# A change to a kernel

A Trainium2 kernel in raw Bass. Each change is traced through the code before it is run; then its result is given, and at the end why.

## The inputs

From the reference program:

~~~python
kernel_name = 'mk_gps_d1_gnn_r8_f2d083'
~~~

The reference program's inputs, by name, type and shape:

~~~text
x: float32 [6250, 256]
src: int32 [100000]
dst: int32 [100000]
edge_type_4: int32 [100000]
L0_gnn_edge_emb: float32 [4, 256]
L0_gnn_Wq: float32 [256, 256]
L0_gnn_bq: float32 [256]
L0_gnn_Wk: float32 [256, 256]
L0_gnn_bk: float32 [256]
L0_gnn_Wv: float32 [256, 256]
L0_gnn_bv: float32 [256]
L0_gnn_Ws: float32 [256, 256]
L0_gnn_bs: float32 [256]
L0_mix_w_qkv: float32 [256, 768]
L0_mix_b_qkv: float32 [768]
L0_mix_norm_g: float32 [256]
L0_mix_norm_b: float32 [256]
L0_mix_w_fc1: float32 [256, 768]
L0_mix_b_fc1: float32 [768]
L0_mix_w_fc2: float32 [768, 256]
L0_mix_b_fc2: float32 [256]
L0_ffn_Wr: float32 [256, 8]
L0_ffn_br: float32 [8]
L0_ffn_W1: float32 [8, 256, 256]
L0_ffn_b1: float32 [8, 256]
L0_ffn_g1: float32 [8, 256]
L0_ffn_be1: float32 [8, 256]
L0_ffn_m1: float32 [8, 256]
L0_ffn_v1: float32 [8, 256]
L0_ffn_W2: float32 [8, 256, 256]
L0_ffn_b2: float32 [8, 256]
L0_ffn_g2: float32 [8, 256]
L0_ffn_be2: float32 [8, 256]
L0_ffn_m2: float32 [8, 256]
L0_ffn_v2: float32 [8, 256]
L0_ffn_Wo: float32 [8, 256, 256]
L0_ffn_bo: float32 [8, 256]
~~~

## The kernel

This version passes the check below. Parts that the changes do not touch are left out, as marked.

~~~python
from contextlib import ExitStack
import concourse.bass as bass
from concourse import mybir
ALU = mybir.AluOpType
ACT = mybir.ActivationFunctionType
AX_X = mybir.AxisListType.X
F32 = mybir.dt.float32
BF16 = mybir.dt.bfloat16
F32R = mybir.dt.float32r
I32 = mybir.dt.int32
U32 = mybir.dt.uint32
P = 128
BIG_NEG = -1.0e30
# ... lines 14 to 16 left out
def gps_layer_kernel(nc, x, src, dst, etype, edge_emb, Wq, bq, Wk, bk, Wv, bv, Ws, bs,
# ... lines 18 to 22 left out
    H, C = 4, 64
# ... lines 24 to 31 left out
    AC = D + H
# ... lines 33 to 54 left out
    HG = G // 2
    NHF = 2 * NGR
    PIECES = 8
    NPOS = NW + HG
    X0 = NPOS * AC - NW * D
    SL = 2 * D + H
    KP = 16
# ... lines 62 to 64 left out
    LOT = (CELLS + 1) * AC
    CH = 8
    CS = CH * HG
    NCH = NHF // CH
    LAG = CH + 3
    WL = H * (CS + 1)
    SHIFT = 3
    U = 2 * KP
    TURNS = NHF // U
    LAST = NHF + LAG + 1
    assert NW % 7 == 0 and NW == NG * TG + 1 and NE == 8 and NHF % CH == 0 and KP % CH == 0 and U % PIECES == 0
    assert TURNS * U // PIECES == NG and (NG + 1) * PIECES + SHIFT < NHF and CS * H <= P
# ... lines 77 to 83 left out
    def row_cells(i):
        return range(AC * cell(i), AC * cell(i) + D), range(AC * cell(i) + D, AC * cell(i) + SL)
    for i in range(CELLS):
        for d in range(1, 2 * CELLS):
            new = range(AC * cell(i + d), AC * cell(i + d) + SL)
# ... lines 89 to 108 left out
    def dense(c, m):
        return m * (U // PIECES) + (c - SHIFT) // PIECES, (c - SHIFT) % PIECES
    FC1 = {3: (0, 1), 4: (2, 3), 5: (4, 5)}
    FC2 = {4: (0,), 5: (1,), 6: (2, 3), 7: (4, 5)}
    with ExitStack() as ctx:
# ... lines 114 to 116 left out
        def sem(name):
            if name not in sems:
                sems[name] = ctx.enter_context(nc.semaphore(name))
            return sems[name]
        nodes = sb("nodes", [P, NPOS * AC], F32)
        ident = sb("ident", [P, P], F32)
        iota_f = sb("iota_f", [P, P], F32)
        ones_row = sb("ones_row", [1, P], F32)
# ... lines 125 to 200 left out
        pen = [mid(f"pen{b}", [CS * H, P + 8], F32) for b in range(2)]
# ... lines 202 to 204 left out
        zeros = mid("zeros", [P, AC], BF16)
        open_f = mid("open_f", [P, H], F32)
        tab_box = mid("tab_box", [P, 3 * (WL + 2)], F32)
        alpha = [mid(f"alpha{b}", [P, CS * H], F32) for b in range(2)]
        ohT = [mid(f"ohT{b}", [P, HG * P], F32) for b in range(2)]
        relq = [mid(f"relq{b}", [P, HG * P], BF16) for b in range(4)]
        segF = mid("segF", [CS * H, P], F32)
        segB = mid("segB", [CS * H, P], F32)
        segD = mid("segD", [CS * H, P], F32)
# ... lines 214 to 234 left out
        FREE = HG * LOT + 2 * HG * P + AC // 2 + H + 3 * (WL + 2)
        assert 2 * WE == 4 * D + AN and 2 * WT <= HELD
        assert FREE <= 4 * WE + 8 * WT and 4 * WE + 9 * WT + 1024 <= FREE + 2 * CS * H + 2 * HG * P + 2 * HG * P
        f_zT = nodes[:, NW * AC:NW * AC + WT]
        assert WT <= (NPOS - NW) * AC
        ps = ctx.enter_context(nc.psum_tensor("ps", [P, 8 * 512], F32))
        wrow, slot_w, base_w = [row_box[32 * i:32 * i + 1, 0:n].bitcast(U32) for i, n in ((1, NSP), (2, NSP), (3, NHF))]
        WE2 = WL + 2
        tab = tab_box[0:1, :]
        links_row = row_box[0:1, 0:2 * WE2]
        run_f = row_box[0:1, 2 * WE2:3 * WE2]
        run_b = row_box[0:1, 3 * WE2:4 * WE2 + 2]
        carry = row_box[0:1, 4 * WE2 + 2:4 * WE2 + 2 + 2 * CS * H]
        open_m = row_box[0:1, 4 * WE2 + 2 + 2 * CS * H:4 * WE2 + 2 + 2 * CS * H + 2 * H]
        assert 4 * WE2 + 2 + 2 * CS * H + 2 * H <= NSP
        def bank(i, a=0, b=512):
# ... lines 251 to 335 left out
        def kvh(i):
            return ring[:, :].rearrange("p (g a) -> p g a", a=LOT)[:, :, AC * cell(i):AC * cell(i) + SL]
# ... lines 338 to 340 left out
        PS_AL = bank(0, AC, AC + P)
        PS_END = [bank(b, AC, AC + CS * H)[0:1, :] for b in (1, 3)]
        PS_ENDS = ps[0:1, 512:512 * 5].rearrange("p (a x) -> p a x", a=2)[:, :, AC:AC + CS * H]
        PS_CAR = bank(0, AC + P, AC + P + 2)
        PS_OPEN = bank(0, AC + P + 4, AC + P + 4 + H)
        PS_EX = bank(2, AC, AC + CS * H)
# ... lines 347 to 374 left out
        def nodes_of(g, n):
            return nodes[:, FSTART[g] * AC:(FSTART[g] + n) * AC].rearrange("p (t a) -> p t a", a=AC)
# ... lines 377 to 383 left out
        def _(sp):
# ... lines 385 to 448 left out
            sp.sem_inc(sem("stored"), CREDIT)
            def landed(t):
                sp.wait_ge(sem(f"tile_moves{t % 4}"), t // 4 * 48 + 48)
                sp.sem_inc(sem("stored"), 1)
# ... lines 453 to 473 left out
            def chunk_load(k, b):
                for h in range(H):
                    sp.dma_start(pen[b][h * CS:(h + 1) * CS, 0:P + 1], penD[ds(k * CS, CS), :]).then_inc(sem(f"chunk_in{b}"), 16)
            def tab_load(k):
                for a in range(3):
                    sp.dma_start(tab[:, WE2 * a + 1:WE2 * a + 1 + WL].rearrange("p (h s) -> p h s", h=H)[:, :, 0:CS],
                                 tabD[a:a + 1, ds(k * CS, CS)].unsqueeze(1).broadcast_to([1, H, CS])).then_inc(sem("tab_in"), 16)
# ... lines 481 to 491 left out
            def step(i, c, m):
# ... lines 493 to 496 left out
                if c % CH == 1 and (not known or i < NHF):
                    k = m * (U // CH) + c // CH
# ... lines 499 to 501 left out
                if c % CH == 4 and (not known or i < NHF):
                    k = m * (U // CH) + c // CH
# ... lines 504 to 508 left out
                if c % KP == 2 and (not known or KP <= i < NHF - KP):
                    b = c // KP
                    for h in range(KVS):
                        s_, seen = kv_seen(i - 3 - h)
                        sp.wait_ge(sem(s_), seen)
# ... lines 514 to 528 left out
            for i in range(NHF):
                step(i, i % U, i // U)
# ... lines 531 to 535 left out
            sp.wait_ge(sem("al_T"), NCH)
# ... lines 537 to 569 left out
        def _(pool):
# ... lines 571 to 574 left out
            pool.memset(ident[:, :], 0.0).then_inc(sem("ident"), 1)
            pool.wait_ge(sem("ident"), 1)
            pool.affine_select(out=ident[:, :], in_=ident[:, :], compare_op=ALU.not_equal, fill=1.0,
                               base=0, pattern=[[-1, P]], channel_multiplier=1).then_inc(sem("ident"), 1)
            pool.memset(ones[:, :], 1.0).then_inc(sem("iotas"), 1)
            pool.memset(ones_row[:, :], 1.0).then_inc(sem("iotas"), 1)
            pool.memset(nodes[:, 0:HG * AC], 0.0).then_inc(sem("acc_zero"), 1)
            pool.memset(links_row[:, :], BIG_NEG).then_inc(sem("acc_zero"), 1)
# ... lines 583 to 589 left out
            def moved(ins):
# ... lines 591 to 593 left out
                pool.sem_inc(sem("sort_seen"), 1)
# ... lines 595 to 616 left out
            _, unsorted = nc.values_load_multi_w_load_instructions(o_flag, engines=(pool.engine,), min_val=0, max_val=1)
# ... lines 618 to 666 left out
            pool.sem_inc(sem("edges_sorted"), 1)
# ... lines 668 to 683 left out
            settled(pool.memset(tabs[1].rearrange("p (k s) -> p k s", s=CS)[:, :, CS - 1:CS], 0.0))
            settled(pool.tensor_copy(tabs[2], joined))
            for t in tabs:
                settled(pool.tensor_scalar(t, t, -BIG_NEG, BIG_NEG, ALU.mult, ALU.add))
# ... lines 688 to 696 left out
            ck = lambda t: t[:, 0:NCH * CS].rearrange("p (k s) -> p k s", s=CS)[:, :, 0]
# ... lines 698 to 702 left out
            pool.sem_inc(sem("marks_made"), 1)
# ... lines 704 to 706 left out
            def gather(i, c, m):
# ... lines 708 to 713 left out
                if i == 2:
                    pool.memset(zeros[:, :], 0.0).then_inc(sem("pass_zero"), 1)
                    pool.memset(tab[:, :], BIG_NEG).then_inc(sem("pass_zero"), 1)
                pool.sem_inc(sem("begun"), 1)
# ... lines 718 to 721 left out
            for i in range(NHF):
                gather(i, i % U, i // U)
        @block.scalar
        def _(act):
            act.wait_ge(sem("ident"), 2)
            act.activation(pick, ident[:, :], ACT.Copy).then_inc(sem("steps_in"), 1)
            act.wait_ge(sem("hist_keys"), 1)
            act.activation(lo_rows, lo_f, ACT.Copy).then_inc(sem("steps_in"), 1)
# ... lines 730 to 744 left out
            act.activation(endF, ps[0:1, 0:NSP], ACT.Copy).then_inc(sem("ends_sb"), 1)
            act.activation(endL, ps[0:1, 1024:1024 + NSP], ACT.Copy).then_inc(sem("ends_sb"), 1)
            act.wait_ge(sem("hist_ps"), done(2 * HI3 - 1))
            act.activation(stepped, bank(4, 0, NK), ACT.Copy).then_inc(sem("ends_sb"), 1)
            act.sem_inc(sem("xs_in"), CREDIT)
            act.wait_ge(sem("w_in"), 224)
            act.activation(w_up, w_gnn, ACT.Copy).then_inc(sem("w_upper"), 1)
            def take_x(t, k):
                act.wait_ge(sem("gram_ps"), reuse(t, 2))
                act.activation(xs[k][:, 0:D], xnode(t), ACT.Copy).then_inc(sem("xs_in"), 1)
# ... lines 755 to 760 left out
            def turned(b):
# ... lines 762 to 765 left out
                act.activation(r4T[b % 2][:, 0:n], bank(2, 0, n)[0:3 * NTYPE, :], ACT.Copy).then_inc(sem("r4T_sb"), 1)
            def upper(b):
# ... lines 768 to 771 left out
                for i in range(NF):
                    last = act.activation(xU[b % 2][:, i * QW:i * QW + n], bank(i, 0, n), ACT.Copy)
# ... lines 774 to 786 left out
            def mix_turned(g, n):
                act.wait_ge(sem("m_T_ps"), g + 1)
                act.activation(halves(m_T[:, :], n), halves(bank(6), n), ACT.Copy).then_inc(sem("m_T_sb"), 1)
# ... lines 790 to 793 left out
                if p == 2:
                    act.wait_ge(sem("m_hT_ps"), g + 1)
                    for i in range(NF):
                        ins = act.activation(m_T[:, i * TG * P:i * TG * P + n * P], bank(6, i * TG * P, i * TG * P + n * P), ACT.Identity,
                                             bias=m_col[:, NF + i:NF + i + 1], scale=m_col[:, i:i + 1])
                    ins.then_inc(sem("m_hT_sb"), 1)
                if p in FC1:
                    for f in FC1[p]:
                        act.wait_ge(sem("fc1_ps"), g * (NM // 2) + (p - 2))
                        act.activation(m_gT[:, f * TG * P:f * TG * P + n * P], bank(6, f % 2 * TG * P, f % 2 * TG * P + n * P), ACT.Gelu,
                                       bias=m_col[:, 2 * NF + f:2 * NF + f + 1]).then_inc(sem("gelu"), 1)
                if p == 7 and nxt:
                    mix_turned(g + 1, nxt)
            def sum_keys(j):
                key = keys[j % 2]
                for g in range(HG):
                    ins = act.activation(key[:, g * P:(g + 1) * P], iota_f[:, :], ACT.Abs, bias=relC[:, ds(j * HG + g, 1)], scale=-1.0)
                ins.then_inc(sem("far_made"), 1)
                act.wait_ge(sem("far_made"), j + 1)
                act.activation(key[:, :], key[:, :], ACT.Relu, bias=1.0, scale=-1.0).then_inc(sem("sum_keys"), 1)
            def spread_weights(k):
                lots = ring[:, :].rearrange("p (g c a) -> p c g a", g=HG, a=AC)
                ex = PS_EX.rearrange("p (h n g) -> p n g h", h=H, g=HG)
                first = 0
                for u in range(1, CH + 1):
                    if u == CH or cell(k * CH + u) < cell(k * CH + u - 1):
                        at = cell(k * CH + first) + 1
                        ins = act.activation(lots[:, at:at + 4 * (u - first - 1) + 1:4, :, D - H:D], ex[:, first:u], ACT.Copy)
                        first = u
                ins.then_inc(sem("a_made"), 1)
            def new_windows(j):
                _, base = nc.values_load_multi_w_load_instructions(base_w[0:1, ds(j, 1)], engines=(act.engine,), min_val=0, max_val=NW - 1)
                act.wait_ge(sem("agg_ps"), j + 1)
                act.activation(nodes[:, ds(base[0] * AC + AC, (HG - 1) * AC)].rearrange("p (s a) -> p s a", s=HG - 1),
                               ps[:, 512:2048].rearrange("p (s a) -> p s a", s=HG - 1)[:, :, 0:AC], ACT.Copy).then_inc(sem("acc_copied"), 1)
            def step(i, c, m):
                known = isinstance(i, int)
                if not known or 0 <= i - LAG < NHF:
                    sum_keys(i - LAG)
                if c % CH == 3 and (not known or i >= LAG and i - LAG < NHF):
                    kk = m * (U // CH) + (c - LAG) // CH
                    act.wait_ge(sem("ex_T"), kk + 1)
                    if not known or i > LAG:
                        act.wait_ge(sem("agg_ps"), i - LAG)
# ... lines 838 to 843 stand in the diff
                    act.activation(open_m[:, 0:H], open_m[:, 0:H], ACT.Exp).then_inc(sem("open_ex"), 1)
                    act.wait_ge(sem("diff_made"), kk + 1)
                    act.activation(segD[:, :], segD[:, :], ACT.Exp).then_inc(sem("ex_made"), 1)
                g, p = dense(c, m)
                if not known or 0 <= g < NG:
                    mix(g, p, TG, 1 if known and g == NG - 1 else TG)
                elif g == NG:
                    mix(g, p, 1, 0)
            act.wait_ge(sem("acc_zero"), 1)
            mix_turned(0, TG)
            for i in range(LAST):
                step(i, i % U, i // U)
            for q in ("f_std", "f_T_sb", "f_exp", "f_wT_sb", "h1_sb", "h2_sb", "h1_up"):
                act.sem_inc(sem(q), CREDIT)
            act.wait_ge(sem("acc_made"), NHF)
            act.wait_ge(sem("e_var"), 1)
            for l in range(2):
                ins = act.activation(e_sc[l], e_sc[l], ACT.Sqrt)
            ins.then_inc(sem("e_std"), 1)
            def first_part(g, b, n, q):
                if q == 1:
                    act.wait_ge(sem("f_var"), done(g))
                    act.activation(f_rs[:, 0:n], f_rs[:, 0:n], ACT.Sqrt).then_inc(sem("f_std"), 1)
                if q == 3:
                    act.wait_ge(sem("f_T_ps"), done(g))
                    for i in range(NF):
                        o = slice(i * QW, i * QW + n * P)
                        act.activation(f_T[b][0][:, o], bank(6 + i, 0, n * P), ACT.Copy)
                        ins = act.activation(f_zT[:, o], bank(6 + i, 0, n * P), ACT.Copy)
                    ins.then_inc(sem("f_T_sb"), 1)
                if q == 5:
                    act.wait_ge(sem("f_sub"), done(g))
                    act.activation(f_lg[:, 0:n * NE], f_lg[:, 0:n * NE], ACT.Exp).then_inc(sem("f_exp"), 1)
                if q == 6:
                    act.wait_ge(sem("f_wT_ps"), done(g))
                    act.activation(f_wT3[:, 0:n * P], bank(6, 0, n * P)[0:3 * NE, :], ACT.Copy).then_inc(sem("f_wT_sb"), 1)
            def layer(l, u, e, n):
                s_ps, s_sb, s_lo = (("l1_ps", "h1_sb", "h1_lo"), ("l2_ps", "h2_sb", "h2_lo"))[l]
                act.wait_ge(sem(s_ps), done(u))
                act.wait_ge(sem(s_lo), reuse(u, 1))
                for m in range(NF):
                    ins = act.activation(f_whole[l][:, m * QW:m * QW + n * P], bank(2 * l + m, 0, n * P), ACT.Relu,
                                         bias=e_sh[l][:, e * NF + m:e * NF + m + 1], scale=e_sc[l][:, e * NF + m:e * NF + m + 1])
                ins.then_inc(sem(s_sb), 1)
                if l == 0:
                    act.wait_ge(sem(s_sb), done(u))
                    act.wait_ge(sem("l2_ps"), reuse(u, 1))
                    act.activation(spread(f_h[l][0], n), spread(f_whole[l], n), ACT.Copy).then_inc(sem("h1_up"), 1)
# ... lines 892 to 900 left out
            def upper(l):
                act.wait_ge(sem(f"layer_in{l}"), 16)
                act.activation(e_upper[l], e_w[l], ACT.Copy).then_inc(sem("e_upper"), 1)
# ... lines 904 to 919 left out
        def _(pe):
            for s in ("qk_ps", "gram_ps", "hist_ps", "f_T_ps", "lg_ps", "f_wT_ps", "bo_ps", "l1_ps", "l2_ps", "l3_ps"):
                pe.sem_inc(sem(s), CREDIT)
            pe.wait_ge(sem("iotas"), 6)
            pe.wait_ge(sem("ident"), 2)
            def turn(rowsrc, first):
                for b in range(NB):
                    last = pe.transpose(bank(first + b // 4, (b % 4) * P, (b % 4 + 1) * P), rowsrc[:, b * P:(b + 1) * P], ident[:, :])
# ... lines 928 to 979 left out
            for i, e in ((0, 0), (1, P - 1)):
                for b in range(NB):
                    last = pe.matmul(ps[0:1, 1024 * i + b * P:1024 * i + (b + 1) * P], keyR[:, b * P + e:b * P + e + 1], ident[:, :], start=True, stop=True)
# ... lines 983 to 995 left out
            pe.matmul(bank(5, 0, NHF + NCH), ones_row[:, :], marks, start=True, stop=True).then_inc(sem("early_ps"), 1)
# ... lines 997 to 1001 left out
            def turn_types(b):
                n = min(QT, NW - b * QT)
                for t in range(n):
                    last = pe.transpose(bank(2, t * P, (t + 1) * P)[0:3 * NTYPE, :],
                                        r4x[:, (b * QT + t) * 3 * NTYPE:(b * QT + t + 1) * 3 * NTYPE].bitcast(F32), ident[:, :])
                last.then_inc(sem("r4T_ps"), 1)
            def turn_x(b):
# ... lines 1009 to 1011 left out
                for i in range(NF):
                    for t in range(n):
                        pe.matmul(bank(i, t * P, (t + 1) * P), xnode(b * QT + t)[:, i * P:(i + 1) * P], ident[:, :],
# ... lines 1015 to 1030 left out
            def attend(r):
                pe.wait_ge(sem("att_sb"), r)
                at = lambda a, n: bank(3, a, a + n)
                if r == 1:
                    for i in range(2):
                        pe.transpose(at(i * P, P)[0:1, :], g_G[:, i, D:D + 1], ident[:, :])
# ... lines 1037 to 1048 left out
                if r == 4:
                    for a in range(2):
                        for i in range(2):
                            last = pe.transpose(at((2 * i + a) * P, P), w_mix[:, a, i * P:(i + 1) * P], ident[:, :])
                if r == 5:
                    for i in range(2):
                        pe.transpose(at(i * P, P), b_mix[:, i * P:(i + 1) * P], ident[:, :])
                    pe.wait_ge(sem("mix_in"), 48)
                    n_ = 2 * NF + NM
                    last = pe.transpose(at(2 * P, n_), a_row[0:n_, :], ident[0:n_, 0:n_])
                if r == 6:
                    pe.wait_ge(sem("a_made_bd"), 1)
                    for i in range(2):
                        last = pe.transpose(at(i * P, P), a_bd[:, i * P:(i + 1) * P], ident[:, :])
# ... lines 1063 to 1086 left out
            def mix_turn(g, n):
# ... lines 1088 to 1090 left out
                for t in range(n):
                    for i in range(NF):
                        last = pe.transpose(bank(6, i * TG * P + t * P, i * TG * P + (t + 1) * P), m_xn[:, t * D + i * P:t * D + (i + 1) * P], ident[:, :])
                last.then_inc(sem("m_T_ps"), 1)
            def mix(g, p, n, nxt):
                if p == 0:
                    pe.wait_ge(sem("m_T_sb"), g + 1)
                    if not isinstance(g, int) or g >= 1:
                        pe.wait_ge(sem("m_out"), g)
                    for t in range(n):
                        for i in range(NF):
                            last = pe.matmul(bank(7, t * D, (t + 1) * D), m_T[:, i * TG * P + t * P:i * TG * P + (t + 1) * P], w_qf[:, i, :], start=(i == 0), stop=(i == 1))
                    last.then_inc(sem("x1_ps"), 1)
                if p == 2:
                    pe.wait_ge(sem("m_z"), g + 1)
                    for t in range(n):
                        for i in range(NF):
                            last = pe.transpose(bank(6, i * TG * P + t * P, i * TG * P + (t + 1) * P), m_xn[:, t * D + i * P:t * D + (i + 1) * P], ident[:, :])
                    last.then_inc(sem("m_hT_ps"), 1)
                if p in FC1:
                    pe.wait_ge(sem("fc_in"), 32)
                    pe.wait_ge(sem("m_hT_sb"), g + 1)
                    if p > 3:
                        pe.wait_ge(sem("gelu"), g * NM + 2 * (p - 3))
                    for f in FC1[p]:
                        for i in range(NF):
                            last = pe.matmul(bank(6, f % 2 * TG * P, f % 2 * TG * P + n * P), w_f1[:, i, f * P:(f + 1) * P], m_T[:, i * TG * P:i * TG * P + n * P], start=(i == 0), stop=(i == 1))
                    last.then_inc(sem("fc1_ps"), 1)
                if p in FC2:
                    pe.wait_ge(sem("gelu"), g * NM + (FC2[p][-1] + 1))
                    pe.wait_ge(sem("m_var"), g + 1)
                    for t in range(n):
                        for f in FC2[p]:
                            last = pe.matmul(bank(7, t * D, (t + 1) * D), m_gT[:, f * TG * P + t * P:f * TG * P + (t + 1) * P], w_f2[:, f, :],
                                             start=(f == 0 and t == 0), stop=(f == NM - 1), skip_group_check=True)
                    if p == 7:
                        last.then_inc(sem("fc2_ps"), 1)
                if p == 7 and nxt:
                    mix_turn(g + 1, nxt)
            IN_RANGE = "the table was held to the range where it was made"
            def windows_of(i):
                return nc.values_load_multi_w_load_instructions(wrow[0:1, ds(i * HG, HG)], engines=(pe.engine,), min_val=0, max_val=NW - 1,
                                                                skip_runtime_bounds_check_because=IN_RANGE)[1]
            def places_of(j):
                return nc.values_load_multi_w_load_instructions(slot_w[0:1, ds(j * HG + 1, HG - 1)], engines=(pe.engine,), min_val=0, max_val=HG - 1,
                                                                skip_runtime_bounds_check_because=IN_RANGE)[1]
            def spread_q(i, c, win):
                pe.wait_ge(sem("ohT_made"), i + 1)
                if not isinstance(i, int) or i >= 1:
                    pe.wait_ge(sem("prod_made"), i)
# ... lines 1141 to 1149 stand in the diff
                    to = ps[:, ds(place[g - 1] * 512, AC)] if g else bank(0, 0, AC)
                    last = pe.matmul(to, keys[j % 2][:, g * P:(g + 1) * P], kvh(j)[:, g, D:SL], start=(g == 0), stop=False, skip_group_check=True)
                last.then_inc(sem("agg_ps"), 1)
# ... lines 1153 to 1158 stand in the diff
                elif g == NG:
# ... lines 1160 to 1198 stand in the diff
            mix_turn(0, TG)
            spread_q(1, 1, windows_of(1))
            for i in range(LAST):
                step(i, i % U, i // U)
            pe.wait_ge(sem("exp_in"), 240)
            pe.wait_ge(sem("acc_made"), NHF)
            pe.wait_ge(sem("acc_copied"), NHF)
            for l in range(2):
                last = pe.transpose(bank(2, l * 80, (l + 1) * 80), e_prow[l][0:80, :], ident[0:80, 0:80])
            last.then_inc(sem("par_turn"), 1)
            def first_part(g, b, n, q):
                if q == 3:
                    pe.wait_ge(sem("f_z_made"), done(g))
                    pe.wait_ge(sem("y_init"), reuse(g, 1))
                    for t in range(n):
                        for i in range(NF):
                            last = pe.transpose(bank(6 + i, t * P, (t + 1) * P), f_z[:, t * D + i * P:t * D + (i + 1) * P], ident[:, :])
                    last.then_inc(sem("f_T_ps"), 1)
                if q == 4:
                    pe.wait_ge(sem("f_T_sb"), done(g))
                    for t in range(n):
                        for i in range(NF):
                            last = pe.matmul(bank(7, t * NE, (t + 1) * NE), f_zT[:, i * QW + t * P:i * QW + (t + 1) * P], e_wr[:, i, :], start=(i == 0), stop=(i == 1))
                    last.then_inc(sem("lg_ps"), 1)
                if q == 6:
                    pe.wait_ge(sem("f_w_made"), done(g))
                    for t in range(n):
                        last = pe.transpose(bank(6, t * P, (t + 1) * P)[0:3 * NE, :], f_w3[:, t * 3 * NE:(t + 1) * 3 * NE].bitcast(F32), ident[:, :])
                    last.then_inc(sem("f_wT_ps"), 1)
                if q == 7:
                    pe.wait_ge(sem("f_wT_sb"), done(g))
                    pe.wait_ge(sem("e_ready"), 3)
                    for t in range(n):
                        last = pe.matmul(ps[:, 6 * 512 + t * D:6 * 512 + (t + 1) * D], f_wT3[:, t * P:(t + 1) * P], e_bo3[:, :], start=True, stop=True)
                    last.then_inc(sem("bo_ps"), 1)
            PASSES = ((0, 0), (0, 1), (1, 0))
            def layer(l, u, e, b, g, n):
                s_ps, s_sb, src_ = (("l1_ps", "h1_sb", f_T[b]), ("l2_ps", "h2_sb", f_h[0]))[l]
                if l == 1:
                    pe.wait_ge(sem("h1_lo"), done(u))
                elif e == 0:
                    pe.wait_ge(sem("f_T_lo"), done(g))
                pe.wait_ge(sem(s_sb), reuse(u, 1))
# ... lines 1242 to 1282 left out
        def _(dve):
            for s in ("oneh", "qk_sb", "f_var", "f_z_made", "f_sub", "f_w_made", "y_init", "y_made", "f_T_lo", "h1_lo", "h2_lo", "h2_up"):
                dve.sem_inc(sem(s), CREDIT)
# ... lines 1286 to 1313 left out
            dve.sem_inc(sem("hist_keys"), 1)
            dve.wait_ge(sem("ident"), 2)
            dve.tensor_copy(swap[:, 0:G], ident[:, 0:G])
            dve.tensor_tensor(swap[:, G:P], ident[:, G:P], ident[:, 0:P - G], ALU.subtract)
            dve.tensor_scalar(fall, iota_f[0:1, :], -1.0, 0.5, ALU.mult, ALU.add)
            dve.memset(ones_b, 1.0).then_inc(sem("steps_in"), 1)
            dve.tensor_tensor(unstep[:, 0:P - 1], ident[:, 0:P - 1], ident[:, 1:P], ALU.subtract)
            link(dve.tensor_tensor(unstep[:, P - 1:P], ident[:, P - 1:P], ident[:, 0:1], ALU.add))
# ... lines 1322 to 1366 left out
            dve.sem_inc(sem("prep_made"), 1)
# ... lines 1368 to 1397 left out
            dve.sem_inc(sem("tables_made"), 1)
# ... lines 1399 to 1403 left out
            dve.tensor_scalar(penA, penA, BIG_NEG, None, ALU.mult).then_inc(sem("tables_made"), 1)
# ... lines 1405 to 1436 left out
            def evacuate(t):
                k, s = t % 2, t % 4
                dve.wait_ge(sem("qk_ps"), done(t))
                dve.scalar_tensor_tensor(out=nodes[:, ds(t * AC + HG * AC, D)], in0=bank(4 + k, 0, D), scalar=1.0 / C ** 0.5, in1=b_gnn[:, 0:D], op0=ALU.mult, op1=ALU.add)
# ... lines 1441 to 1454 left out
            def attended(r):
# ... lines 1456 to 1480 left out
                if r == 7:
                    qf = bank(3).rearrange("p (a d) -> p a d", a=2)
                    for a in range(2):
                        dve.tensor_tensor(w_qf[:, a, a * P:(a + 1) * P], qf[:, a, a * P:(a + 1) * P], ident[:, :], ALU.add)
# ... lines 1485 to 1509 left out
            def chained(name, base):
                state = [0]
                def add(ins):
                    state[0] += 1
                    ins.then_inc(sem(name), 1)
                    dve.wait_ge(sem(name), base + state[0])
                return add, state
            def mix(g, p, n):
                go, state = chained("mchain", g * 6 + {0: 0, 1: 3, 3: 4, 4: 5}.get(p, 6))
                three = lambda t: t[:, 0:n * D].rearrange("p (t d) -> p t d", d=D)
                brow = lambda row: row.unsqueeze(1).broadcast_to([P, n, D])
                if p == 0:
                    dve.wait_ge(sem("x1_ps"), g + 1)
                    go(dve.tensor_tensor(three(m_x1), three(bank(7)), brow(b_qf[:, :]), ALU.add))
                    for t in range(n):
                        ins = dve.bn_stats(m_st[:, t * 6:(t + 1) * 6], m_x1[:, t * D:(t + 1) * D])
                    go(ins)
                    dve.memset(spare[:, 1:2], 0.0)
                    for t in range(n):
                        ins = dve.bn_aggr(m_mv[:, t * 2:(t + 1) * 2], m_st[:, t * 6:(t + 1) * 6])
                    go(ins)
                    dve.tensor_scalar(m_rs[:, 0:n], m_mv[:, 0:2 * n].rearrange("p (t c) -> p c t", c=2)[:, 1, :], EPS, None, ALU.add).then_inc(sem("m_var"), 1)
                if p == 1:
                    dve.wait_ge(sem("m_std"), g + 1)
                    go(dve.reciprocal(m_rs[:, 0:n], m_rs[:, 0:n]))
                    for t in range(n):
                        ins = dve.tensor_scalar(m_xn[:, t * D:(t + 1) * D], m_x1[:, t * D:(t + 1) * D], m_mv[:, 2 * t:2 * t + 1], m_rs[:, t:t + 1], ALU.subtract, ALU.mult)
                    ins.then_inc(sem("m_z"), 1)
                if p == 3:
                    dve.wait_ge(sem("m_sx_in"), g * 16 + 16)
                    go(dve.tensor_tensor(m_sx[:, 0:n * D], m_sx[:, 0:n * D], m_x1[:, 0:n * D], ALU.add))
                if p == 4:
                    go(dve.tensor_tensor(three(m_sx), three(m_sx), brow(b_out[:, :]), ALU.add))
                if p == 7:
                    mix_out(g, n)
            def mix_out(g, n):
                dve.wait_ge(sem("fc2_ps"), g + 1)
                dve.tensor_tensor(m_sx[:, 0:n * D], bank(7, 0, n * D), m_sx[:, 0:n * D], ALU.add).then_inc(sem("m_out"), 1)
            def row_one_hots(i, c, m):
                dve.wait_ge(sem(f"relq_in{c % 4}"), m * (U // 4 * 16) + (c // 4 * 16 + 16))
                if not isinstance(i, int) or i >= 2:
                    dve.wait_ge(sem("qg_ps"), i - 1)
                dve.tensor_scalar(ohT[c % 2][:, :], relq[c % 4][:, :], iota_p[:, 0:1], None, ALU.is_equal).then_inc(sem("ohT_made"), 1)
            def products(i, c, m):
                s_, seen = kv_seen(i)
                dve.wait_ge(sem(s_), seen)
                dve.wait_ge(sem("qg_ps"), i + 1)
                k = kvh(i)[:, :, 0:D]
                dve.tensor_tensor(k, k, ps[:, 2048:3072].rearrange("p (g d) -> p g d", g=HG), ALU.mult).then_inc(sem("prod_made"), 1)
            def scores(i, c, k):
                dve.wait_ge(sem("prod_made"), i + 1)
                if c % CH == 0 and (not isinstance(i, int) or i >= 2 * CH):
                    dve.wait_ge(sem("al_T"), k - 1)
                dve.tensor_reduce(alpha[c // CH % 2][:, :].rearrange("p (h s) -> p s h", h=H)[:, c % CH * HG:(c % CH + 1) * HG, :],
                                  kvh(i)[:, :, 0:D].rearrange("p g (h c) -> p g h c", c=C), AX_X, ALU.add).then_inc(sem("alpha_made"), 1)
            def sums_seen(i):
                if not isinstance(i, int) or i > LAG:
                    dve.wait_ge(sem("agg_ps"), i - LAG)
            def segment_max(k, b, seen, go):
                dve.wait_ge(sem(f"chunk_in{b}"), seen)
                dve.wait_ge(sem("al_T"), k + 1)
                go(dve.tensor_tensor_scan(segF[:, :], pen[b][:, 0:P], PS_AL[0:CS * H, :], BIG_NEG, ALU.add, ALU.max))
                dve.tensor_tensor_scan(segB[:, ::-1], pen[b][:, 1:P + 1][:, ::-1], segF[:, ::-1], BIG_NEG, ALU.add, ALU.max).then_inc(sem("seg_max"), 1)
            def carries(k, go):
# ... lines 1574 to 1584 stand in the diff
                dve.tensor_tensor(grid(carry[:, 0:CS * H], CS), grid(run_f[:, 0:WL], n)[:, :, 0:CS], grid(cp[:, 1:WL + 1], n)[:, :, 0:CS], ALU.add)
                dve.tensor_tensor(grid(carry[:, CS * H:2 * CS * H], CS), grid(run_b[:, 2:WE2], n)[:, :, 0:CS], grid(cp[:, 2:WE2], n)[:, :, 0:CS], ALU.add).then_inc(sem("carry_made"), 1)
                first = grid(X, n)[:, :, 0]
                go(dve.tensor_tensor(open_m[:, H:2 * H], first, grid(run_b[:, 0:WL], n)[:, :, 1], ALU.max))
                if not isinstance(k, int) or k >= 1:
                    dve.wait_ge(sem("open_T"), k)
                go(dve.tensor_tensor(open_m[:, 0:H], first, open_m[:, H:2 * H], ALU.subtract))
                dve.tensor_copy(first, grid(run_f[:, 0:WL], n)[:, :, CS]).then_inc(sem("open_diff"), 1)
            def differences(k, b, go):
                dve.wait_ge(sem("carry_T"), k + 1)
                if not isinstance(k, int) or k >= 1:
                    dve.wait_ge(sem("ex_T"), k)
                go(dve.tensor_tensor_scan(segF[:, :], pen[b][:, 0:P], PS_AL[0:CS * H, :], PS_CAR[0:CS * H, 0:1], ALU.add, ALU.max))
                go(dve.tensor_tensor_scan(segB[:, ::-1], pen[b][:, 1:P + 1][:, ::-1], segF[:, ::-1], PS_CAR[0:CS * H, 1:2], ALU.add, ALU.max))
                dve.tensor_tensor(segD[:, :], PS_AL[0:CS * H, :], segB[:, :], ALU.subtract).then_inc(sem("diff_made"), 1)
            def open_factor(k):
                dve.wait_ge(sem("open_T"), k + 1)
                dve.tensor_scalar(open_f[:, :], PS_OPEN, openC[:, ds(k, 1)], keptC[:, ds(k, 1)], ALU.mult, ALU.add).then_inc(sem("open_f"), 1)
            def weigh(j):
                kv = kvh(j)
                v4 = kv[:, :, D:2 * D].rearrange("p g (h c) -> p g h c", h=H)
                dve.tensor_tensor(v4, v4, kv[:, :, 2 * D:SL].unsqueeze(3).broadcast_to([P, HG, H, C]), ALU.mult).then_inc(sem("oh2_made"), 1)
            def add_up(j, cj, go):
                _, base = nc.values_load_multi_w_load_instructions(base_w[0:1, ds(j, 1)], engines=(dve.engine,), min_val=0, max_val=NW - 1)
                dve.wait_ge(sem("agg_ps"), j + 1)
                if not isinstance(j, int) or j >= 1:
                    dve.wait_ge(sem("acc_copied"), j)
                acc = nodes[:, ds(base[0] * AC, AC)]
                if cj % CH == 0:
                    go(dve.tensor_tensor(acc[:, 0:D].rearrange("p (h c) -> p h c", h=H), acc[:, 0:D].rearrange("p (h c) -> p h c", h=H),
                                         open_f[:, :].unsqueeze(2).broadcast_to([P, H, C]), ALU.mult))
                    go(dve.tensor_tensor(acc[:, D:AC], acc[:, D:AC], open_f[:, :], ALU.mult))
                    dve.tensor_tensor(acc, acc, bank(0, 0, AC), ALU.add).then_inc(sem("acc_made"), 1)
                else:
                    dve.scalar_tensor_tensor(out=acc, in0=acc, scalar=follows[:, ds(j, 1)], in1=bank(0, 0, AC), op0=ALU.mult, op1=ALU.add).then_inc(sem("acc_made"), 1)
            def step(i, c, m):
                known = isinstance(i, int)
                k = lambda d: m * (U // CH) + (c - d) // CH
                if not known or i + 1 < NHF:
                    row_one_hots(i + 1, (c + 1) % U, m + (c + 1) // U)
                if not known or i < NHF:
                    products(i, c, m)
                    scores(i, c, k(0))
# ... lines 1628 to 1648 stand in the diff
                g, p = dense(c, m)
                if not known or 0 <= g < NG:
                    mix(g, p, TG)
                elif g == NG:
                    mix(g, p, 1)
            dve.wait_ge(sem("acc_zero"), 2)
            row_one_hots(0, 0, 0)
            for i in range(LAST):
                step(i, i % U, i // U)
            dve.wait_ge(sem("acc_made"), NHF)
            dve.wait_ge(sem("acc_copied"), NHF)
            dve.wait_ge(sem("par_turn"), 1)
            for l in range(2):
                link(dve.tensor_copy(e_par[l], bank(2, l * 80, (l + 1) * 80)))
                ins = dve.tensor_scalar(e_sc[l], e_par[l][:, 64:80], 0.001, None, ALU.add)
            ins.then_inc(sem("e_var"), 1)
            dve.wait_ge(sem("e_std"), 1)
            for l in range(2):
                pg, pb, pbe, pm = [e_par[l][:, 16 * i:16 * (i + 1)] for i in range(4)]
                link(dve.reciprocal(e_sc[l], e_sc[l]))
                link(dve.tensor_tensor(e_sc[l], e_sc[l], pg, ALU.mult))
                link(dve.tensor_tensor(e_sh[l], pb, pm, ALU.subtract))
                link(dve.tensor_tensor(e_sh[l], e_sh[l], e_sc[l], ALU.mult))
                link(dve.tensor_tensor(e_sh[l], e_sh[l], pbe, ALU.add))
            dve.sem_inc(sem("e_ready"), 1)
            def first_part(g, b, n, q, go):
                av = nodes_of(g, n)
                y = av[:, :, 0:D]
                rows_of = lambda t: t[:, 0:n * D].rearrange("p (t d) -> p t d", d=D)
                l3 = f_lg[:, 0:n * NE].rearrange("p (t e) -> p t e", e=NE)
                if q == 0:
                    go(dve.tensor_scalar(f_rc[:, 0:n * H].rearrange("p (t h) -> p t h", h=H), av[:, :, D:AC], 1e-16, None, ALU.add))
                    go(dve.reciprocal(f_rc[:, 0:n * H], f_rc[:, 0:n * H]))
                    y4 = y.rearrange("p t (h c) -> p t h c", h=H)
                    go(dve.tensor_tensor(y4, y4,
                                         f_rc[:, 0:n * H].rearrange("p (t h) -> p t h", h=H).unsqueeze(3).broadcast_to([P, n, H, C]), ALU.mult))
                    dve.wait_ge(sem("res_in"), g * 16 + 16)
                    go(dve.tensor_tensor(y, y, rows_of(f_res), ALU.add))
                    for t in range(n):
                        ins = dve.bn_stats(f_st[:, t * 6:(t + 1) * 6], y[:, t, :])
                    go(ins)
                    dve.memset(spare[:, 1:2], 0.0)
                    for t in range(n):
                        ins = dve.bn_aggr(f_mv[:, t * 2:(t + 1) * 2], f_st[:, t * 6:(t + 1) * 6])
# ... lines 1693 to 1734 left out
            def experts(g, b, n, nxt):
                go, state = chained("fchain", (g + 1) * 13)
# ... lines 1737 to 1758 left out
            go, _ = chained("fchain", 0)
# ... lines 1760 to 1807 left out
~~~

## The check

Each version is built for the chip and then run in the instruction-level simulator with its race detector on. The run must end, and the outputs must be finite and agree with the reference within bounds. A version can fail by a data race, a semaphore race, a deadlock, NaN or inf, wrong values, a read of memory that it has not written, or a refusal by the build. The simulator fills memory that was never written with NaN and refuses most reads of bytes that still belong to an earlier tile. The race detector takes semaphore waits and drains, with what follows from them, as order. Queue order serves between TensorE's matmuls and transposes, except in the row-tile case below; on another engine it does not order a compute instruction's write after an earlier compute instruction's read, whatever the distance. It also counts as data races, when nothing orders them, two engines on one PSUM bank and 32-partition quadrant, reads included; two matmuls from different row tiles of one tiling mode into one bank and quadrant; and two Pool instructions in which different Q7 cores both read or both write the same 16 partitions, the cores being counted from each operand's start partition. A wait on an engine's compute instruction covers its earlier compute instructions. Most reads of SBUF or PSUM bytes last written under another tensor's name are refused, padding included.

## Change 1, to the kernel above

~~~diff
--- before.py
+++ after.py
@@ -838,6 +838,11 @@
                     spread_weights(kk)
                 if not known or i >= LAG + 1:
                     new_windows(i - (LAG + 1))
+                if c % CH == 1 and CH < i < CH + 1 + NHF:
+                    kk = m * (U // CH) + (c - (CH + 1)) // CH
+                    act.wait_ge(sem("ends_T"), kk + 1)
+                    act.activation(links_row[:, :].rearrange("p (a x) -> p a x", a=2)[:, :, 1:1 + WL].rearrange("p a (h s) -> p a h s", h=H)[:, :, :, 0:CS],
+                                   PS_ENDS.rearrange("p a (h s) -> p a h s", h=H), ACT.Copy).then_inc(sem("links_in"), 1)
                 if c % CH == 2 and (not known or i >= CH + 2 and i - (CH + 2) < NHF):
                     kk = m * (U // CH) + (c - (CH + 2)) // CH
                     act.wait_ge(sem("open_diff"), kk + 1)
@@ -1141,9 +1146,10 @@
                 for g in range(HG):
                     last = pe.matmul(ps[:, 2048 + D * g:2048 + D * (g + 1)], ohT[c % 2][:, g * P:(g + 1) * P], nodes[:, ds(win[g] * AC + HG * AC, D)], start=True, stop=True)
                 last.then_inc(sem("qg_ps"), 1)
-            def gather_up(j, place, width):
+            def clear(width):
                 for g in range(1, HG):
                     pe.matmul(bank(g, 0, width), zeros[:, 0:P], zeros[:, 0:width], start=True, stop=False, skip_group_check=True)
+            def gather_up(j, place):
                 pe.wait_ge(sem("sum_keys"), j + 1)
                 pe.wait_ge(sem("oh2_made"), j + 1)
                 for g in range(HG):
@@ -1153,6 +1159,13 @@
             def step(i, c, m):
                 known = isinstance(i, int)
                 k = lambda d: m * (U // CH) + (c - d) // CH
+                if c % CH == 1 and CH < i < CH + 1 + NHF:
+                    if i > LAG:
+                        pe.wait_ge(sem("acc_copied"), i - LAG)
+                    pe.wait_ge(sem("seg_max"), k(CH + 1) + 1)
+                    pe.sem_inc(sem("begun"), 1)
+                    pe.matmul(PS_END[0], segF[:, P - 1:P], ident[0:CS * H, 0:CS * H], start=True, stop=True)
+                    pe.matmul(PS_END[1], segB[:, 0:1], ident[0:CS * H, 0:CS * H], start=True, stop=True).then_inc(sem("ends_T"), 1)
                 g, p = dense(c, m)
                 if not known or 0 <= g < NG:
                     mix(g, p, TG, 1 if known and g == NG - 1 else TG)
@@ -1160,39 +1173,39 @@
                     mix(g, p, 1, 0)
                 place = places_of(i - LAG) if not known or 0 <= i - LAG < NHF else None
                 win = windows_of(i + 2) if not known or i + 2 < NHF else None
-                if not known or i > LAG:
-                    pe.wait_ge(sem("acc_made"), i - LAG)
+                if i > LAG:
                     pe.wait_ge(sem("acc_copied"), i - LAG)
-                if known and i == LAG:
+                if i == LAG:
                     pe.wait_ge(sem("a_made"), 1)
                     pe.wait_ge(sem("pass_zero"), 1)
-                if c % CH == 3 and (not known or 0 <= i - LAG < NHF):
+                if c % CH == 1 and CH < i < CH + 1 + NHF:
+                    pe.wait_ge(sem("links_in"), k(CH + 1) + 1)
+                if 0 <= i - LAG < NHF:
+                    clear(AC if i == LAG else 4)
+                if i > LAG:
+                    pe.wait_ge(sem("acc_made"), i - LAG)
+                if c % CH == 3 and 0 <= i - LAG < NHF:
                     pe.wait_ge(sem("open_f"), k(LAG) + 1)
-                if c % CH == CH - 1 and (not known or i < NHF):
+                if c % CH == CH - 1 and i < NHF:
                     pe.wait_ge(sem("alpha_made"), i + 1)
-                    if not known or i >= CH:
+                    if i >= CH:
                         pe.wait_ge(sem("diff_made"), k(0))
                     pe.sem_inc(sem("begun"), 1)
                     pe.transpose(PS_AL[0:CS * H, :], alpha[c // CH % 2][:, :], ident[:, :]).then_inc(sem("al_T"), 1)
-                if c % CH == 0 and (not known or i >= CH and i - CH < NHF):
-                    pe.wait_ge(sem("seg_max"), k(CH) + 1)
+                if c % CH == 2 and CH + 2 <= i < CH + 2 + NHF:
+                    pe.wait_ge(sem("open_ex"), k(CH + 2) + 1)
+                    pe.wait_ge(sem("ex_made"), k(CH + 2) + 1)
                     pe.sem_inc(sem("begun"), 1)
-                    pe.matmul(PS_END[0], segF[:, P - 1:P], ident[0:CS * H, 0:CS * H], start=True, stop=True)
-                    pe.matmul(PS_END[1], segB[:, 0:1], ident[0:CS * H, 0:CS * H], start=True, stop=True).then_inc(sem("ends_T"), 1)
-                if c % CH == 1 and (not known or i >= CH + 1 and i - (CH + 1) < NHF):
+                    pe.matmul(PS_OPEN, ones_row[:, :], open_m[:, 0:H], start=True, stop=True).then_inc(sem("open_T"), 1)
+                    pe.transpose(PS_EX, segD[:, :], ident[0:CS * H, 0:CS * H]).then_inc(sem("ex_T"), 1)
+                if 0 <= i - LAG < NHF:
+                    gather_up(i - LAG, place)
+                if c % CH == 1 and CH < i < CH + 1 + NHF:
                     pe.wait_ge(sem("carry_made"), k(CH + 1) + 1)
                     pe.sem_inc(sem("begun"), 1)
                     for a in range(2):
                         last = pe.matmul(PS_CAR[0:CS * H, a:a + 1], carry[:, a * CS * H:(a + 1) * CS * H], ones_row[:, 0:1], start=True, stop=True)
                     last.then_inc(sem("carry_T"), 1)
-                if c % CH == 2 and (not known or i >= CH + 2 and i - (CH + 2) < NHF):
-                    pe.wait_ge(sem("open_ex"), k(CH + 2) + 1)
-                    pe.wait_ge(sem("ex_made"), k(CH + 2) + 1)
-                    pe.sem_inc(sem("begun"), 1)
-                    pe.matmul(PS_OPEN, ones_row[:, :], open_m[:, 0:H], start=True, stop=True).then_inc(sem("open_T"), 1)
-                    pe.transpose(PS_EX, segD[:, :], ident[0:CS * H, 0:CS * H]).then_inc(sem("ex_T"), 1)
-                if not known or 0 <= i - LAG < NHF:
-                    gather_up(i - LAG, place, AC if known and i == LAG else 4)
                 if win:
                     spread_q(i + 2, c + 2, win)
             spread_q(0, 0, windows_of(0))
@@ -1574,11 +1587,7 @@
                 X, Y = links_row[:, 0:WL], links_row[:, WE2:WE2 + WL + 1]
                 chF, chB, cp = tab[:, 0:WL], tab[:, WE2:WE2 + WL + 1], tab[:, 2 * WE2:3 * WE2]
                 dve.wait_ge(sem("tab_in"), 48 * (k + 1))
-                dve.wait_ge(sem("ends_T"), k + 1)
-                if k >= 1:
-                    dve.wait_ge(sem("acc_copied"), k * CH + (CH + 1) - LAG)
-                go(dve.tensor_copy(links_row[:, :].rearrange("p (a x) -> p a x", a=2)[:, :, 1:1 + H * (CS + 1)].rearrange("p a (h s) -> p a h s", h=H)[:, :, :, 0:CS],
-                                   PS_ENDS.rearrange("p a (h s) -> p a h s", h=H)))
+                dve.wait_ge(sem("links_in"), k + 1)
                 dve.tensor_tensor_scan(run_f[:, 0:WL], chF, X, BIG_NEG, ALU.add, ALU.max)
                 go(dve.tensor_tensor_scan(run_b[:, 0:WL + 1][:, ::-1], chB[:, ::-1], Y[:, ::-1], BIG_NEG, ALU.add, ALU.max))
                 n = CS + 1
@@ -1628,21 +1637,21 @@
                 ch = lambda d: (c - d) % U // CH
                 if c % CH == 2 and (not known or i >= CH + 2 and i - (CH + 2) < NHF):
                     sums_seen(i)
-                    go, _ = chained("schain", k(CH + 2) * 9 + 5)
+                    go, _ = chained("schain", k(CH + 2) * 8 + 4)
                     differences(k(CH + 2), ch(CH + 2) % 2, go)
                 if not known or 0 <= i - LAG < NHF:
                     if (c - LAG) % CH == 0:
                         dve.wait_ge(sem("a_made"), k(LAG) + 1)
                     weigh(i - LAG)
                 if not known or i - LAG - 1 >= 0:
-                    go, _ = chained("schain", k(LAG + 1) * 9 + 7)
+                    go, _ = chained("schain", k(LAG + 1) * 8 + 6)
                     add_up(i - (LAG + 1), (c - LAG - 1) % U, go)
                 if c % CH == 0 and (not known or i >= CH and i - CH < NHF):
                     seen = (m + (c - CH) // U) * (U // CH // 2 * 64) + (ch(CH) // 2 * 64 + 64)
-                    go, _ = chained("schain", k(CH) * 9)
+                    go, _ = chained("schain", k(CH) * 8)
                     segment_max(k(CH), ch(CH) % 2, seen, go)
                 if c % CH == 1 and (not known or i >= CH + 1 and i - (CH + 1) < NHF):
-                    go, _ = chained("schain", k(CH + 1) * 9 + 1)
+                    go, _ = chained("schain", k(CH + 1) * 8 + 1)
                     carries(k(CH + 1), go)
                 if c % CH == 3 and (not known or 0 <= i - LAG < NHF):
                     open_factor(k(LAG))
~~~

### Trace

1. The diff, hunk by hunk.
- Hunk 1 (ScalarE `step`): adds, at `c % CH == 1`, i = 9, 17, …, a wait on `ends_T` and a Copy from `PS_ENDS` (banks 1 and 3, partition 0, columns AC onward) into `links_row`; increments the new `links_in`.
- Hunk 2 (TensorE): splits `clear(width)` (start=True zero matmuls into banks 1..HG-1) out of `gather_up`.
- Hunk 3: moves the `PS_END` matmuls from the middle of `c % CH == 0` steps to the top of `c % CH == 1` steps, behind `acc_copied`, `seg_max`.
- Hunk 4: puts `clear` behind `acc_copied` and `links_in`, with `acc_made` after it; `PS_CAR` matmuls move after `gather_up`; `PS_OPEN`/`PS_EX` stay before it.
- Hunk 5 (VectorE `carries`): drops the `ends_T` and `acc_copied` waits and the chained copy; waits on `links_in`.
- Hunk 6: `schain` bases go from 9 per chunk to 8.

2. Constants. CH = 8, LAG = 11. `ps[:, 512:2048]` split into HG-1 pieces, together with `clear` over `bank(g)` for g in 1..HG-1, gives HG = 4. So CS = 32 and CS·H = 128. `ps[:, 2048:3072]` over 4 groups gives D = 256, so AC = 260. `PS_END` holds columns 260..387 of banks 1 and 3.

3. `schain` counts. Per chunk k the `go` calls are: `segment_max` 1; `carries` now 3 (`run_b` scan, max, subtract); `differences` 2; `add_up` 2 when `cj % CH == 0`. The total is 8. The bases are 8k, 8k+1, 8k+4 and 8k+6, which match 1, +3, +2. Program order for k = 0 is i = 8, 9, 10, 12; for k = 1 it is 16, 17, 18, 20. The counts agree.

4. Chunk index. `(c - 9) // 8` with `m * (U // CH)` = 4m: i = 9 gives 0, i = 17 gives 1, and i = 33 (m = 1, c = 1) gives 4 + (-1) = 3 = (33-9)/8. The last trip is i = NHF+1, with k = NCH-1. ScalarE, TensorE and VectorE use the same trips, so `ends_T`, `links_in` and `carry_made` each get NCH increments.

5. Is there a wait cycle? Take i = 17.
- TensorE top needs `acc_copied >= 6`, from ScalarE `new_windows(5)` in step 17. That needs `agg_ps >= 6`, from TensorE step 16.
- It needs `seg_max >= 2`, from VectorE step 16.
- ScalarE copies after `new_windows(5)`, needing only `ends_T >= 2`.
- TensorE `mix` at c = 17 has p = (17-3) % 8 = 6 and waits `gelu >= g*NM + 4`. ScalarE gave that at p = 4, in step 15.
- `gather_up(6)` needs `sum_keys >= 7` (first in ScalarE's step 17) and `oh2_made >= 7` from `weigh(6)`, which precedes `carries` on VectorE.
- `acc_made >= 6` comes from `add_up(5)`, also before `carries`.
- `carries` needs `links_in >= 2`, then TensorE's `carry_made >= 2` is met.

At i = 18, `sums_seen` needs `agg_ps >= 7` and `differences` needs `carry_T >= 2`, both from TensorE step 17. At i = 9 TensorE's `c % CH == 1` blocks wait only for `seg_max >= 1`, `links_in >= 1` and `carry_made >= 1`. Every chain points backwards.

6. Banks 1 and 3, quadrant 0. The Trainium skill ("PSUM — Partial Sum Buffer") says two engines on one bank and quadrant collide even at disjoint columns.
- The `PS_END` writes follow ScalarE's `new_windows(i-12)` read through `acc_copied >= i - LAG`.
- They follow the previous chunk's links copy through TensorE's earlier `links_in` wait.
- The ScalarE copy follows them through `ends_T`, incremented on the second matmul and covering the first.
- `clear` and `gather_up` follow the copy through `pe.wait_ge(sem("links_in"), k(CH + 1) + 1)`.
- Between the two, `mix` writes banks 6 and 7 only.
- At i = NHF+1, j = NHF-10 is still in range and the same waits stand.

For i = 9, some earlier users of banks 1 and 3 are in left-out lines; the original wrote these banks one step earlier still.

7. `clear` ahead of `acc_made`. `add_up` reads `bank(0, 0, AC)` only, and `clear` writes banks 1–3, whose reader is ScalarE, covered by `acc_copied`. The bank-0 writers `PS_AL`, `PS_OPEN` and `gather_up` all come after the `acc_made` wait. At i = 11, `zeros` is covered by `pass_zero >= 1`, placed before `clear`.

8. Written-bits. The same page says a first matmul clears the bits over its whole bank and quadrants. `clear` still clears banks 1–3 on all quadrants after `PS_END` and before the start=False accumulations. Between them come only `PS_AL` and `PS_OPEN` (bank 0) and the `PS_EX` transpose into bank 2.

That transpose clears bank 2's bits again and may set them only on columns 260..387. Columns 0..3 hold zero from `clear`, so overwriting and adding to zero agree. Columns 4..259 are bit-clear either way. The bank-2 sums do not change.

In bank 0, `PS_CAR` (start=True) now lands after `gather_up(j)`. It clears bits and leaves the data; `add_up` reads the data, and the next group opens with `start=(g == 0)`.

9. Bank 0 after that move: does `PS_CAR` overlap a VectorE read? At i = 17, `gather_up(6)` raises `agg_ps` to 7, then `PS_CAR` is written after `carry_made >= 2`.
- Earlier VectorE reads (`add_up(5)`, `segment_max`) precede the instruction that increments `carry_made`, so they are covered.
- Later reads are in step 18, where `differences` comes first with `dve.wait_ge(sem("carry_T"), k + 1)`, and `add_up(6)` follows it on the same queue.

The carry_T wait therefore orders `add_up(6)` behind `PS_CAR`. `differences` reading bank 0 against `gather_up(7)` is covered by `ex_made`, which follows `diff_made`.

10. `links_row`, now written by ScalarE. It writes positions 1..32 of each 33-long head segment. VectorE's `tensor_copy(first, …)` writes positions 33h, so the two sets are disjoint.
- Write after read: chunk k-1's scans read X and Y. ScalarE waits `open_diff >= k` at step 8(k-1)+10, on the last instruction of `carries`, before its copy at 8k+9.
- First write against Pool's `memset(links_row, BIG_NEG)`: ScalarE itself waits only `acc_zero >= 1`. However, `ends_T >= 1` follows `seg_max >= 1`, and VectorE issued that after `acc_zero >= 2`. The order is transitive.
- The name is the same view of `row_box`. The 4-dim access pattern is fp32 from PSUM on ScalarE, like `spread_weights`, with a later step of 1024 elements inside the row of `ps`.

11. `segF` and `segB`, now read a step later. TensorE reads them at the top of step 8k+9. `differences(k)` overwrites them after `carry_T >= k+1`, issued later on TensorE. `segment_max(k+1)` comes later still on VectorE. The read side is `seg_max >= k+1`.

12. Removed waits. `ends_T` on VectorE is implied by `links_in`. `acc_copied` kept VectorE and ScalarE apart on banks 1 and 3, and VectorE no longer reads them there. The ScalarE copy and `new_windows` are both reads on one engine, writing different bytes. `spread_weights` reads bank 2 at c % 8 = 3 after `agg_ps >= i - LAG`, and `clear` at that step follows `acc_copied` from the later `new_windows`. The number of `begun` increments is unchanged.

13. Weighing. No cycle, count mismatch or unordered access was found in the printed lines. The riskiest new access is the `PS_CAR` write after `agg_ps` is raised, against `add_up` in bank 0; `dve.wait_ge(sem("carry_T"), k + 1)` in `differences` closes it. Next is the ScalarE read of banks 1 and 3, closed by TensorE's `links_in` wait. The version is expected to pass.

Verdict before the run: it passes the check (chance of passing: 80 in 100).

### Result

The version failed with a data race.

~~~text
PsumBankConflict: PSUM bank conflict (core 0): PE WRITE(ps) and the earlier DVE READ(ps) both use PSUM bank 0, partitions 0-31, and nothing orders them: the earlier instruction is DVE instruction #654 and engine PE is only synchronized with DVE instructions through #653.
Prior Instruction I-41291 : DVE TensorScalarPtr wait:S[al_T]>=2 out=[dt.float32@segF_set:[[128, 128], [1, 128]]] in=[dt.float32@pen1_set:[[136, 128], [1, 128]], -1000000000000000000000000000000, dt.float32@ps_set+260:[[4096, 128], [1, 128]]] op0=AluOpType.add reverse0=False op1=AluOpType.max reverse1=False apply_transpose=False is_tensor_scalar_addr=False is_scalar_tensor_tensor=True is_tensor_tensor_scan=True negate_second_output=False  update:S[schain]++1
Current Instruction I-16196 :  PE Matmult wait:S[oh2_made]>=6 out=[dt.float32@ps_set:[[4096, 128], [1, 260]]] in=[dt.float32@ring_set+5456:[[22880, 128], [1, 260]], dt.float32@keys1_set:[[512, 128], [1, 128]]] start_tensor_calc=True stop_tensor_calc=False tile_size=(128, 128) tile_position=(0, 0) 
~~~

## Trying a fix

The message pairs VectorE's first scan of `segment_max(1)` (`al_T` >= 2, reading `ps` from column 260, `PS_AL`) with TensorE's g = 0 matmul of `gather_up(5)` (`oh2_made` >= 6, columns 0 to 259). Both lie in step 16 and bank 0. On VectorE `weigh(5)` raises `oh2_made` to 6 and `add_up(4)` raises `acc_made` to 5 before `segment_max(1)`, so neither TensorE wait covers the scan. The old `c % CH == 0` block waited `seg_max` >= `k(CH) + 1` ahead of `gather_up`; moving it with the `PS_END` matmuls to step 17 removed that order. A repair can supply the wait before the step-16 matmul; the `PS_END` matmuls can stay moved. Other printed bank-0 writes keep an ordering wait: `acc_made`, `diff_made`, `ex_made`, `open_f` or `carry_made`.

~~~diff
--- before.py
+++ after.py
@@ -1193,4 +1193,6 @@
                     pe.sem_inc(sem("begun"), 1)
                     pe.transpose(PS_AL[0:CS * H, :], alpha[c // CH % 2][:, :], ident[:, :]).then_inc(sem("al_T"), 1)
+                if c % CH == 0 and CH <= i < CH + NHF:
+                    pe.wait_ge(sem("seg_max"), k(CH) + 1)
                 if c % CH == 2 and CH + 2 <= i < CH + 2 + NHF:
                     pe.wait_ge(sem("open_ex"), k(CH + 2) + 1)
~~~

`seg_max` is raised by the scan after the reported one, so its wait covers the `PS_AL` read before `gather_up(5)`. At i = 16 the count is 2; at i = NHF it is NCH. No cycle arises: `segment_max(1)` needs `al_T` from step 15, and `add_up(4)` ahead of it needs `agg_ps` >= 5, also step 15. The unpatched order already carried this wait. The remaining risk is a second fault in the moved `PS_CAR` writes or in `links_row`. Chance of passing: 86 in 100.

The patched version passed the check.

The pass confirms that the `seg_max` wait closes the reported conflict; the patched version was not run on a chip. The patch cures the fault. In the `c % CH == 0` steps, `gather_up` now gives up its overlap with the `segB` scan too, which reads only SBUF. The forecast's "The unpatched order already carried this wait" is false of the failing version: only the kernel before the change had it.

## Why change 1 failed

The deciding rule is in the Trainium skill ("PSUM — Partial Sum Buffer"): two engines on one bank and quadrant collide even at disjoint columns. Before the change, TensorE's wait on `seg_max` in the `c % CH == 0` steps kept the g = 0 matmul of `gather_up` behind the `PS_AL` read of `segment_max`.

A run on a chip could go wrong: by that page, overlap raises a collision error and mostly gives the reader wrong data. Both instructions come after `add_up(4)` and neither waits for the other, so they can overlap.

The trace in hindsight. Step 12, "Removed waits", listed `ends_T` and `acc_copied` on VectorE and left out TensorE's `seg_max` wait, which left the `c % CH == 0` step. Step 11 treated that wait as guarding only `segF` and `segB`. It was assumed without checking that the wait served only the matmuls it travelled with.

Step 7 closed bank 0 with the `acc_made` wait, which covers `add_up` but not `segment_max`, issued after it in VectorE's `step`. Step 9 checked `segment_max` against `PS_CAR` alone. Bank 0 was run by hand at steps 17 and 18, never at step 16. Step 13's "No cycle, count mismatch or unordered access" was therefore false on the last item. The counts in steps 2 to 5 hold on recount.

To carry over. When a block moves to a later loop step together with its semaphore wait, list every instruction that used to stand behind that wait on the same engine, and check each of their accesses that no other wait orders against the other engines' accesses from the step that lost the wait on: in SBUF by bytes, in PSUM by bank and quadrant, disjoint columns included.
